# A change to a kernel

A Trainium2 kernel in raw Bass. Each change is traced through the code before it is run; then its result is given, and at the end why.

## The inputs

From the reference program:

~~~python
kernel_name = 'mk_adaln_d1_jaxref_r8_271a69'
~~~

The reference program's inputs, by name, type and shape:

~~~text
L0_attn_y_all: float32 [1, 2048, 128]
L0_attn_Wq: float32 [128, 128]
L0_attn_bq: float32 [128]
L0_attn_Wk: float32 [128, 128]
L0_attn_bk: float32 [128]
L0_attn_Wv: float32 [128, 128]
L0_attn_bv: float32 [128]
L0_attn_Wo: float32 [128, 128]
L0_attn_bo: float32 [128]
L0_ffn_w_router: float32 [128, 16]
L0_ffn_b_router: float32 [16]
L0_ffn_w1: float32 [512, 128]
L0_ffn_b1: float32 [512]
L0_ffn_w2: float32 [128, 512]
L0_ffn_b2: float32 [128]
L0_c: float32 [1, 128]
L0_wmod: float32 [128, 768]
~~~

## The kernel

This version passes the check below. Parts that the changes do not touch are left out, as marked.

~~~python
from contextlib import ExitStack
import concourse.bass as bass
from concourse import mybir
ALU = mybir.AluOpType
ACT = mybir.ActivationFunctionType
AX = mybir.AxisListType
F32 = mybir.dt.float32
F32R = mybir.dt.float32r
BF16 = mybir.dt.bfloat16
P = 128
GT = 4
GW = GT * P
EPS = 1e-5
FAR = -1e30
FURTHEST = 3e38
WAKE = 32
Q = 32
# ... lines 18 to 30 stand in the diff
z0 i0 i1 z10 i2 i3 i4 i5 z1 i6 i7 f0 i8 f1 i9 z2 z6 q0 z3 z4 z7 a0 a1 a2 a3 n1 p2 p1 p0 b0 q1 s0 s1 a4 a5 z5 s2 a6 s3 a7 n2 w0 a8 a9
w1 w2 w3 a10 a11 p4 z9 p6 z8 b1 q2 o0 n3 s4 a12 p5 a13 s5 s6 a14 s7 a15 a16 w4 s8 a17 w5 a18 s9 a19 q3 a20 s10
a21 w6 a22 s11 a23 w7 a24 w8 b2 w9 a25 w10 s12 a26 s13 a27 s14 w11 s15 a28 a29 w12 s16 o1 s17 s18 s19 a30 a31
s20 w13 s21 a32 w14 a33 s22 a34 w15 a35 s23 w16 a36 a37 w17 w18 a38 a39 n4 w19 w20 b3 w21 r0 w22 s24 s25 h0 z11
s26 w23 s27 s28 m0 s29 w24 n5 o2 s30 s31 h1 s32 r1 w25 w26 w27 h2 s33 w28 s34 w29 m1 w30 h3 n6 s35 s36 s37 r2
s38 w31 w32 w33 h4 w34 w35 w36 s39 m2 w37 w38 w39 h5 d0 o3 d1 d2 d3 h6 h7 d4 h8 d5 h9 d6 n7 d7 h10 r3 d8 h11 d9
# ... lines 37 to 46 stand in the diff
l19 l20 l21 p5 l22 z9 u3 l24 l25 l26 l27 l28 l29 l30 p6 l31 k0 l32 l33 k1 l34 l35 l36 k2 l37 l38 k3 k4 k5 p7 k6
k7 k8 k9 k10 k11 z12
"""
def adaln_attention_sparse_ffn(nc, x_in, wq_in, bq_in, wk_in, bk_in, wv_in, bv_in, wo_in, bo_in,
                               wr_in, br_in, w1_in, b1_in, w2_in, b2_in, c_in, wmod_in, out):
    _, T, D = x_in.shape
    HID = w1_in.shape[0]
    NBLK = wr_in.shape[1]
    TOPK = NBLK // 4
    BLK = HID // NBLK
    NT = T // P
    NG = T // GW
    NH = HID // P
# ... lines 60 to 62 left out
    QSCALE = float(D) ** -0.5
    assert D == P and wq_in.shape[1] == P and HID == GW and NG == 4
    chunk_of = [(g, r, c) for g in range(NG) for r in range(GT) for c in range(g + 1)]
    def chunk_no(g, r, c):
        return sum(GT * (k + 1) for k in range(g)) + r * (g + 1) + c
    def chunk_width(g, r, c):
        return GW if c < g else P * (r + 1)
    tile_of = [(g, j) for g in range(NG) for j in range(GT * (g + 1))]
    def tile_no(g, j):
        return sum(GT * (k + 1) for k in range(g)) + j
    from_col = [P * max(0, j - GT * g) for g, j in tile_of]
    TILES = len(tile_of)
    def whole(t):
        return from_col[t] == GW - P
    def vector_splits(t):
        return t in VECTOR_SPLITS
    def splits_to(t, by_vector):
# ... lines 80 to 90 stand in the diff
        for word in plan.split():
            steps[word[0]](int(word[1:]))
    with ExitStack() as ctx:
        def sb(name, shape, dt=F32):
            return ctx.enter_context(nc.sbuf_tensor(name, shape, dt))
        def sem(name):
            return ctx.enter_context(nc.semaphore(name))
        bank = [ctx.enter_context(nc.psum_tensor(f"bank{i}", [P, GW], F32)) for i in range(8)]
        score_bank = bank[0:3]
        turn_bank = bank[3:5]
        ctx_bank, norm_bank, proj_bank = bank[5], bank[6], bank[7]
        x = sb("x", [P, NT, D])
        xn1 = sb("xn1", [P, NG, GT, D])
        xn2 = sb("xn2", [P, 2, GT, D])
        z_hi, z_lo = sb("z_hi", [P, NT, D], F32R), sb("z_lo", [P, NT, D], F32R)
        zt_hi, zt_lo = sb("zt_hi", [P, T], F32R), sb("zt_lo", [P, T], F32R)
        g_hi, g_lo = sb("g_hi", [P, T], F32R), sb("g_lo", [P, T], F32R)
        h_hi, h_lo = sb("h_hi", [P, T], F32R), sb("h_lo", [P, T], F32R)
        p_last = sb("p_last", [P, P])
        p_full = sb("p_full", [P, 2, GW])
        p_hi, p_lo = sb("p_hi", [P, RING, GW], F32R), sb("p_lo", [P, RING, GW], F32R)
        ctx_sb = sb("ctx_sb", [P, GW])
# ... lines 113 to 119 stand in the diff
        bias_pad = sb("bias_pad", [P, 2, P])
        b1_row, br_row = sb("b1_row", [1, HID]), sb("br_row", [1, NBLK])
        bo_row, bo_gated = sb("bo_row", [1, P]), sb("bo_gated", [1, P])
        base = sb("base", [P, P])
        lift1, lift2 = sb("lift1", [P, P]), sb("lift2", [P, P])
# ... lines 125 to 127 left out
        x_due, hid_last = sb("x_due", [P, 2, P]), sb("hid_last", [P, NH, GW // 2])
        back = sb("back", [P, P + 1])
        w1 = sb("w1", [P, NH, P])
        w1_t = sb("w1_t", [P, HID])
        w2, w2_gated = sb("w2", [P, HID]), sb("w2_gated", [P, HID])
# ... lines 133 to 138 left out
        wmod = sb("wmod", [P, 6 * D])
# ... lines 140 to 142 left out
        silu = sb("silu", [P, 3])
# ... lines 144 to 156 left out
        mv = sb("mv", [P, 2, NT, 2])
        rstd = sb("rstd", [P, 2, NT])
# ... lines 159 to 164 left out
        shut, spread = sb("shut", [P, GW], BF16), sb("spread", [P, P], BF16)
# ... lines 166 to 173 left out
        x_in_s = [sem(f"x_loaded{g}") for g in range(NG)]
        c_in_s, mod1_in_s, mod2_in_s, wq_in_s, wk_in_s, wv_in_s, wo_in_s = (
            sem(n) for n in ("c_loaded", "wmod1_loaded", "wmod2_loaded", "wq_loaded", "wk_loaded", "wv_loaded", "wo_loaded"))
        bias_qk_in_s, bv_in_s, bo_in_s, w1_in_s, b1_in_s, w2_in_s, wr_in_s, b2_in_s = (
            sem(n) for n in ("bias_qk_loaded", "bv_loaded", "bo_loaded", "w1_loaded", "b1_loaded", "w2_loaded", "router_loaded", "b2_loaded"))
        x_first_s, first_applied = sem("x_first_loaded"), sem("first_applied")
        first_stats, first_power, first_turned, first_hi = (
            sem(n) for n in ("first_stats", "first_power", "first_turned", "first_hi"))
        pads_made = sem("pads_made")
        stored = [sem(f"stored{g}") for g in range(NG)]
        ident_made, copies_made, causal_made, future_made, unseen_made, warm_made, filler_made, base_made, ones_made, keys_made, spread_made = (
            sem(n) for n in ("ident_made", "copies_made", "causal_made", "future_made", "unseen_made", "warm_made", "filler_made", "base_made", "ones_made", "keys_made", "spread_made"))
        tanh_c_s, silu_s, mod_mm, mod_out, lift_s, gate_s = (
            sem(n) for n in ("tanh_c_s", "silu_s", "mod_mm", "mod_out", "lift_s", "gate_s"))
        wqk_mm, wqk_t_s, fold_mm, fold_hi_s, fold_lo_s = (
            sem(n) for n in ("wqk_mm", "wqk_t_s", "fold_mm", "fold_hi_s", "fold_lo_s"))
        wv_mm, wv_t_s, back_mm, ga_row_s, back_s, back_bias_s = (
            sem(n) for n in ("wv_mm", "wv_t_s", "back_mm", "ga_row_s", "back_s", "back_bias_s"))
        w1_turned, w1_t_s, w1_mm, w1_full_s, w1_bias_s, w1_hi_s, w1_lo_s = (
            sem(n) for n in ("w1_turned", "w1_t_s", "w1_mm", "w1_full_s", "w1_bias_s", "w1_hi_s", "w1_lo_s"))
        w2_turned, w2_hi_s, w2_lo_s, wr_mm, wr_full_s, wr_s = (
# ... lines 195 to 201 stand in the diff
        turn_mm, turn_out, first_max_mm, first_max = (sem(n) for n in ("turn_mm", "turn_out", "first_max_mm", "first_max"))
        scored, p_hi_s, p_full_s, p_bank_s = sem("scored"), sem("p_hi_s"), sem("p_full_s"), sem("p_bank_s")
        p_lo_pool, p_lo_dve, pv_done = sem("p_lo_pool"), sem("p_lo_dve"), sem("pv_done")
        ctx_out = sem("ctx_out")
        logits_mm, keys_s, chosen_s, chosen_turned, keep_s = (
            sem(n) for n in ("logits_mm", "keys_s", "chosen_s", "chosen_turned", "keep_s"))
        hid_hi_s, hid_lo_dve, hid_lo_pool = (sem(n) for n in ("hid_hi_s", "hid_lo_dve", "hid_lo_pool"))
        y_mm, y_out, y_turned, res_s = (sem(n) for n in ("y_mm", "y_out", "y_turned", "res_s"))
        w2_gated_s, gbb2_mm, gbb2_row_s, x_due_s = (sem(n) for n in ("w2_gated_s", "gbb2_mm", "gbb2_row_s", "x_due_s"))
        hid_last_s, row_mm, row_res_s = sem("hid_last_s"), sem("row_mm"), sem("row_res_s")
# ... lines 212 to 214 left out
        def grp(a, g):
            return a[:, g * GW:(g + 1) * GW]
        def tile(a, n):
            return a[:, n * P:(n + 1) * P]
# ... lines 219 to 224 left out
        def norm_half(n, first, second):
            return grp(first if n < NG else second, n % NG)
        def norm_applied(n):
# ... lines 228 to 230 left out
            return xn_by_act if by_act else xn_by_dve, sum(scalar_applies(k) == by_act for k in range(1, n + 1))
        def one_turn(g):
            return g in ONE_TURNS
# ... lines 234 to 237 left out
        def hid_lo_done(n):
            by_vector = vector_halves(n)
            return hid_lo_dve if by_vector else hid_lo_pool, sum(vector_halves(k) == by_vector for k in range(n + 1))
# ... lines 241 to 243 left out
        def hidden_to(t):
            return sum(hides(k) for k in range(t + 1))
# ... lines 246 to 250 left out
        def split_done(t):
            by_vector = vector_splits(t)
            return p_lo_dve if by_vector else p_lo_pool, splits_to(t, by_vector)
        def turned_bank(word, k=0):
# ... lines 255 to 268 stand in the diff
        back_cols, gate_cols = (norm_bank[:, k * P:(k + 1) * P] for k in (0, 1))
        up_bank, down_bank, router_cols = ctx_bank, ctx_bank, ctx_bank[:, 0:NBLK]
        def first_bank(i):
            return (norm_bank, turn_bank[1])[i]
        def y_bank(n):
            return (proj_bank, proj_bank, score_bank[1], proj_bank)[n]
        def result_bank(n):
            return (ctx_bank, score_bank[2], ctx_bank, score_bank[2])[n]
        def row_bank(i):
            return (norm_bank, score_bank[0])[i]
        def highest(g):
            return sums_bank(g)[:, GW // 2 + GT * NBLK:GW // 2 + GT * NBLK + GT]
        def sums_bank(g):
            return norm_bank if g < NG - 1 else score_bank[0]
        def store_row(queue, i):
# ... lines 284 to 290 stand in the diff
            def load(dst, src, done):
                sp.dma_start(dst, src).then_inc(done, 16)
            def load_column(n, src, done):
                load(cols[:, n:n + 1], src.rearrange("(p o) -> p o", o=1), done)
            def load_x(g):
                load(tokens(x, g), x_tiles[g], x_in_s[g])
            def load_bias(n, src, done):
                load(bias_pad[0:1, n, :], row(src), done)
# ... lines 299 to 305 left out
            load(wmod[:, 2 * D:], wmod_in[:, 2 * D:], mod2_in_s)
            load(w1[:], w1_in.rearrange("(p m) d -> p m d", p=P), w1_in_s)
            load(wv[:], wv_in, wv_in_s)
            load_x(2)
            load(w2[:], w2_in, w2_in_s)
# ... lines 311 to 315 left out
            load(b1_row[:], row(b1_in), b1_in_s)
            load(wr[:], wr_in, wr_in_s)
            load(br_row[:], row(br_in), wr_in_s)
            for n in range(NG):
# ... lines 320 to 326 stand in the diff
        @block.gpsimd
        def _(pool):
            steps = [0]
            def ahead(ins):
                steps[0] += 1
                ins.then_inc(pool_step, 1)
            def step(ins):
                ahead(ins)
                pool.wait_ge(pool_step, steps[0])
            def power(n):
                k, g = n // NG, n % NG
                t = slice(g * GT, g * GT + GT)
                pool.wait_ge(stats, n + 1)
                if scalar_applies(n):
                    ahead(pool.tensor_scalar(neg_mean[:, k, t], mv[:, k, t, 0], -1.0, None, ALU.mult))
                step(pool.tensor_scalar(rstd[:, k, t], mv[:, k, t, 1], EPS, None, ALU.add))
                last = pool.tensor_tensor(rstd[:, k, t], rstd[:, k, t], pow_half[:], ALU.pow)
                if scalar_applies(n):
                    step(last)
                    last = pool.tensor_tensor(mean_rstd[:, k, t], neg_mean[:, k, t], rstd[:, k, t], ALU.mult)
                last.then_inc(power_s, 1)
# ... lines 348 to 354 stand in the diff
                pool.tensor_tensor(tokens(z_lo, g), norm_rows(g), tokens(z_hi, g).bitcast(F32),
                                   ALU.subtract).then_inc(z_tok_s, 1)
            def gates():
                both = slice(GA, GB + 1)
                step(pool.tensor_scalar(half_sign[:], mod[:, both], 0.0, 0.5, ALU.is_ge, ALU.subtract))
                step(pool.tensor_tensor(gate[:, both], mod[:, both], half_sign[:], ALU.mult))
                step(pool.tensor_scalar(gate[:, both], gate[:, both], 4.0, 0.5, ALU.mult, ALU.max))
                step(pool.tensor_tensor(gate[:, both], gate[:, both], half_sign[:], ALU.mult))
                pool.tensor_scalar(ga_wide[:], ident[:], 0.0, gate[:, GA:GA + 1], ALU.mult, ALU.add).then_inc(gate_s, 1)
                pool.wait_ge(b2_in_s, 16)
                step(pool.tensor_scalar(gbb2[:], gate[:, GB:GB + 1], cols[:, B2:B2 + 1], None, ALU.mult))
                pool.tensor_scalar(gbb2_wide[:], ident[:], 0.0, gbb2[:], ALU.mult, ALU.add).then_inc(gate_s, 1)
            def prepare(i):
                if i == 0:
                    pool.memset(pow_half[:], -0.5)
                    step(pool.memset(ident[:], 0.0))
# ... lines 371 to 375 left out
                elif i == 1:
                    step(pool.memset(causal_full[:], 0.0))
                    step(pool.affine_select(out=causal_full[:], in_=causal_full[:], compare_op=ALU.is_ge, fill=FAR, base=0,
# ... lines 379 to 381 left out
                elif i == 7:
                    step(pool.memset(future[:], 0.0))
                    pool.affine_select(out=future[:, GW - P:], in_=future[:, GW - P:], compare_op=ALU.is_ge, fill=FAR, base=0,
                                       pattern=[[-1, P]], channel_multiplier=1).then_inc(future_made, 1)
                elif i == 8:
                    step(pool.memset(unseen[:], 0.0))
# ... lines 388 to 408 left out
                elif i == 13:
                    pool.wait_ge(ga_row_s, 1)
                    pool.wait_ge(bo_in_s, 16)
                    step(pool.tensor_tensor(bo_gated[:], bo_row[:], ga_row[0:1, :], ALU.mult))
                    pool.wait_ge(back_s, 1)
                    pool.tensor_tensor(back[0:1, 0:P], back[0:1, 0:P], bo_gated[:], ALU.add).then_inc(back_bias_s, 1)
                elif i == 4:
                    ahead(pool.memset(unchosen[:, :, NBLK:], 0.0))
                    step(pool.memset(spread_full[:], FAR))
                    step(pool.affine_select(out=spread_full[:], in_=spread_full[:], compare_op=ALU.is_ge, fill=0.0, base=0,
                                            pattern=[[1, P]], channel_multiplier=-PER))
                    step(pool.affine_select(out=spread_full[:], in_=spread_full[:], compare_op=ALU.is_ge, fill=0.0,
# ... lines 421 to 432 left out
            run(GPSIMD_PLAN, {"z": prepare, "j": first_half_power, "p": power, "u": token_halves, "l": split, "k": hidden_low})
        @block.scalar
        def _(act):
            act.dma_start(cols[:, C:C + 1], c_in.rearrange("o p -> p o")).then_inc(c_in_s, 16)
            act.dma_start(wmod[:, 0:2 * D], wmod_in[:, 0:2 * D]).then_inc(mod1_in_s, 16)
# ... lines 438 to 440 left out
            def prepare(i):
                if i == 0:
                    act.wait_ge(c_in_s, 16)
                    nc.scalar.activation(silu[:, 0:1], cols[:, C:C + 1], ACT.Identity, scale=0.5)
                    nc.scalar.activation(silu[:, 1:2], cols[:, C:C + 1], ACT.Tanh, scale=0.5).then_inc(tanh_c_s, 1)
                    act.wait_ge(tanh_c_s, 1)
                    nc.scalar.activation(silu[:, 2:3], silu[:, 1:2], ACT.Identity, scale=silu[:, 0:1],
                                         bias=silu[:, 0:1]).then_inc(silu_s, 1)
                elif i == 2:
                    act.wait_ge(mod_mm, 2)
                    nc.scalar.copy(lift1[:, 0:1], proj_bank[:, SA:SA + 1]).then_inc(lift_s, 1)
# ... lines 452 to 457 stand in the diff
                elif i == 4:
                    act.wait_ge(wv_mm, 1)
                    act.wait_ge(bv_in_s, 16)
                    nc.scalar.copy(wv_t[:, 1:], value_cols[:, 1:])
                    nc.scalar.activation(wv_t[:, 0:1], value_cols[:, 0:1], ACT.Identity, bias=cols[:, BV:BV + 1]).then_inc(wv_t_s, 1)
                elif i == 5:
                    act.wait_ge(back_mm, 1)
                    nc.scalar.copy(ga_row[:], gate_cols).then_inc(ga_row_s, 1)
                elif i == 6:
                    act.wait_ge(w1_turned, 1)
                    nc.scalar.copy(w1_t[:], up_bank[:]).then_inc(w1_t_s, 1)
                elif i == 11:
# ... lines 470 to 472 left out
                    nc.scalar.copy(lift2[:, 0:1], mod[:, SB_:SB_ + 1]).then_inc(lift_s, 1)
                elif i == 12:
                    act.wait_ge(wr_mm, 1)
                    nc.scalar.copy(wr_full[:], router_cols).then_inc(wr_full_s, 1)
                elif i == 9:
                    act.wait_ge(w1_mm, 1)
                    nc.scalar.copy(w1_full[:], up_bank[:]).then_inc(w1_full_s, 1)
                elif i == 7:
                    act.wait_ge(w1_bias_s, 1)
                    nc.scalar.copy(w1t_hi[:], w1_full[:]).then_inc(w1_hi_s, 1)
                elif i == 13:
                    act.wait_ge(w2_in_s, 16)
                    act.wait_ge(gate_s, 1)
                    nc.scalar.activation(w2_gated[:], w2[:], ACT.Identity, scale=gate[:, GB:GB + 1]).then_inc(w2_gated_s, 1)
                elif i == 14:
                    act.wait_ge(gbb2_mm, 1)
                    nc.scalar.copy(gbb2_row[:], proj_bank[:, 0:P]).then_inc(gbb2_row_s, 1)
                elif i == 15:
                    store_row(act, 0)
                elif i == 8:
                    act.wait_ge(w2_turned, 1)
                    nc.scalar.copy(w2_full[:], down_bank[:])
                    nc.scalar.copy(w2t_hi[:], down_bank[:]).then_inc(w2_hi_s, 1)
            def apply(n):
# ... lines 497 to 502 left out
                for i in range(GT):
                    t = n % NG * GT + i
                    last = nc.scalar.activation(norm_rows(n)[:, i, 1:], x[:, t, 1:], ACT.Identity,
                                                bias=mean_rstd[:, k, t:t + 1], scale=rstd[:, k, t:t + 1])
                last.then_inc(xn_by_act, 1)
            def first_high(i):
                half = slice(i * GW // 2, (i + 1) * GW // 2)
                act.wait_ge(xt_mm if i else first_turned, 1)
                nc.scalar.copy(zt_hi[:, half], first_bank(i)[:, 0:GW // 2]).then_inc(nt_hi_s if i else first_hi, 1)
            def norm_high(n):
                act.wait_ge(xt_mm, n + 1)
                nc.scalar.copy(norm_half(n, zt_hi, h_hi), norm_bank[:]).then_inc(nt_hi_s, 1)
# ... lines 515 to 530 stand in the diff
            def exps(t):
                s, w = t % RING, from_col[t]
                src = score_bank[t % SCORE_BANKS][:, w:]
                if hides(t):
                    act.wait_ge(score_hid, hidden_to(t))
# ... lines 536 to 539 left out
                if whole(t):
                    nc.scalar.activation(p_last[:], src, ACT.Exp).then_inc(p_hi_s, 1)
                    return
                nc.scalar.activation(p_hi[:, s, w:], src, ACT.Exp).then_inc(p_hi_s, 1)
                if vector_splits(t):
                    nc.scalar.activation(src, src, ACT.Exp).then_inc(p_bank_s, 1)
                else:
# ... lines 547 to 549 left out
                    nc.scalar.activation(p_full[:, n % 2, w:], src, ACT.Exp).then_inc(p_full_s, 1)
            def ctx_copy(g):
                act.wait_ge(pv_done, tile_no(g + 1, 0))
                if g >= 1:
                    act.wait_ge(*filled(f"o{g - 1}", 1))
                nc.scalar.copy(ctx_sb[:], ctx_bank[:]).then_inc(ctx_out, 1)
            def keep_copy(g):
                act.wait_ge(chosen_turned, g + 1)
                if g in shut_by_tensor:
                    nc.scalar.copy(shut[:], norm_bank[:, 0:GW // 2].bitcast(BF16)).then_inc(keep_s, 1)
                else:
                    keeps, chose = grp(keep, g), norm_bank[:, 0:GW // 2].bitcast(BF16)
# ... lines 562 to 564 left out
                    nc.scalar.copy(keeps, chose).then_inc(keep_s, 1)
            def hidden(n):
                by_tensor = n // NH in shut_by_tensor
                act.wait_ge(*(filled if by_tensor else emptied)(f"h{n}"))
                if n >= NH:
                    act.wait_ge(y_mm, n - NH + 1)
                if by_tensor:
                    half = GW // 2
                    nc.scalar.activation(hid_hi[:, n % NH, 0:half], turned_bank(f"h{n}")[:, 0:half], ACT.Relu).then_inc(hid_hi_s, 1)
                    nc.scalar.activation(hid_last[:, n % NH, :], turned_bank(f"h{n}")[:, half:], ACT.Relu).then_inc(hid_last_s, 1)
                    return
                nc.scalar.copy(hid_hi[:, n % NH, :], hid_full[:, n % 2, :]).then_inc(hid_hi_s, 1)
            def y_copy(n):
                g, part = n, result_part(n)
                act.wait_ge(y_mm, NH * (n + 1))
                if n == 0:
                    act.wait_ge(gate_s, 2)
# ... lines 582 to 588 stand in the diff
            steps = [0]
            def step(ins):
                steps[0] += 1
                ins.then_inc(dve_step, 1)
                dve.wait_ge(dve_step, steps[0])
            def norm_stats(n):
                k, g = n // NG, n % NG
                s = slice(g * GT, (g + 1) * GT)
# ... lines 597 to 602 left out
                step(last)
                for i in range(GT):
                    last = nc.vector.bn_aggr(mv[:, k, g * GT + i, :], st[:, k, g * GT + i, :])
                last.then_inc(stats, 1)
            def first_stat(i):
                dve.wait_ge(x_in_s[0] if i else x_first_s, 16)
                for t in (2 * i, 2 * i + 1):
                    last = nc.vector.bn_stats(st[:, 0, t, :], x[:, t, :])
# ... lines 611 to 617 stand in the diff
                    dve.wait_ge(ones_made, 1)
                for t in (2 * i, 2 * i + 1):
                    nc.vector.tensor_scalar(norm_rows(0)[:, t, 1:], x[:, t, 1:], mv[:, 0, t, 0:1],
                                            rstd[:, 0, t:t + 1], ALU.subtract, ALU.mult).then_inc(first_applied, 1)
            def apply(n):
                dve.wait_ge(power_s, n + 1)
                for i in range(GT):
                    t = n * GT + i
                    last = nc.vector.tensor_scalar(norm_rows(n)[:, i, 1:], x[:, t, 1:], mv[:, 0, t, 0:1],
                                                   rstd[:, 0, t:t + 1], ALU.subtract, ALU.mult)
                last.then_inc(xn_by_dve, 1)
            def first_low(i):
                half = slice(i * GW // 2, (i + 1) * GW // 2)
                dve.wait_ge(nt_hi_s if i else first_hi, 1)
                last = nc.vector.tensor_tensor(zt_lo[:, half], first_bank(i)[:, 0:GW // 2], zt_hi[:, half].bitcast(F32),
# ... lines 633 to 639 left out
            def q_low(g):
                dve.wait_ge(q_hi_s, g + 1)
                nc.vector.tensor_tensor(grp(g_lo, g), proj_bank[:], grp(g_hi, g).bitcast(F32),
                                        ALU.subtract).then_inc(q_lo_s, 1)
            def row_max(k):
                g, r, c = chunk_of[k]
                n, w = g * GT + r, chunk_width(g, r, c)
                top = nmax[:, g, Q * r:Q * r + 1]
# ... lines 648 to 653 left out
                src = turned_bank(f"a{k}")[:, 0:w]
                dve.wait_ge(*filled(f"a{k}"))
                if c < g:
                    nc.vector.tensor_reduce(cmax[:, n, c:c + 1], src, AX.X, ALU.max, negate=True).then_inc(turn_out, 1)
                    return
                if masked_by_tensor(g):
                    last = nc.vector.tensor_reduce(cmax[:, n, c:c + 1], src, AX.X, ALU.max, negate=True)
                else:
                    dve.wait_ge(future_made, 1)
                    last = nc.vector.tensor_tensor_reduce(out=src, in0=src, in1=future[:, GW - w:], scale=-1.0, scalar=FURTHEST,
                                                          op0=ALU.add, op1=ALU.min, accum_out=cmax[:, n, c:c + 1])
                last.then_inc(turn_out, 1)
                if r == GT - 1:
                    dve.wait_ge(*emptied(f"a{k}"))
# ... lines 668 to 674 stand in the diff
                if one_turn(g):
                    for r in range(GT):
                        last = nc.vector.tensor_copy(tile(g_lo, g * GT + r)[0:1, :], src[Q * r:Q * r + 1, 0:P])
                else:
                    last = nc.vector.tensor_copy(grp(g_lo, g)[0:1, :], src[0:1, :])
                last.then_inc(turn_out, 1)
            def hide(t):
                w = from_col[t]
                later = score_bank[t % SCORE_BANKS][:, w:w + P]
# ... lines 684 to 686 left out
                nc.vector.tensor_tensor(later, later, unseen[:], ALU.add).then_inc(score_hid, 1)
            def split(t):
                s, w = t % RING, from_col[t]
                dve.wait_ge(p_bank_s, splits_to(t, True))
                nc.vector.tensor_tensor(p_lo[:, s, w:], score_bank[t % SCORE_BANKS][:, w:], p_hi[:, s, w:].bitcast(F32),
                                        ALU.subtract).then_inc(p_lo_dve, 1)
            def attention_out(g):
                for half in range(2):
                    src = turned_bank(f"o{g}", half)[:].rearrange("p (i d) -> p i d", i=2)
                    t = g * GT + 2 * half
                    dve.wait_ge(*filled(f"o{g}", half))
                    step(nc.vector.reciprocal(rden[:, t:t + 2], src[:, :, P]))
                    for i in range(2):
                        last = nc.vector.scalar_tensor_tensor(out=x[:, t + i, :], in0=src[:, i, 0:P],
                                                              scalar=rden[:, t + i:t + i + 1], in1=x[:, t + i, :],
                                                              op0=ALU.mult, op1=ALU.add)
                    last.then_inc(turn_out, 1)
            def logits(g):
                sums = sums_bank(g)[:, 0:GT * 2 * NBLK].rearrange("p (i s e) -> p i s e", i=GT, s=2)
                dve.wait_ge(logits_mm, g + 1)
                if g in SWUNG:
                    for i in range(GT):
                        last = nc.vector.transpose(swung_sums[Q * i:Q * i + Q].rearrange("p b s e -> p (b s e)"),
                                                   norm_bank[0:Q, i * P:(i + 1) * P])
                    step(last)
# ... lines 712 to 714 left out
                logit = sums_bank(g)[:, GW // 2:GW // 2 + GT * NBLK].rearrange("p (i e) -> p i e", i=GT)
# ... lines 716 to 718 left out
                step(nc.vector.tensor_reduce(lmax[:], logit, AX.X, ALU.max))
                most = lmax[:].rearrange("p (i o) -> p i o", o=1).broadcast_to([P, GT, NBLK])
                nc.vector.scalar_tensor_tensor(out=keys[:, :, 0:NBLK], in0=most, scalar=UNDER, in1=logit, op0=ALU.add,
                                               op1=ALU.max).then_inc(keys_s, 1)
            def choose(g):
# ... lines 724 to 726 left out
                step(last)
                for i in range(GT):
                    last = nc.vector.match_replace(marked[:, i, :], top8[:, i, :], keys[:, i, :], FURTHEST)
                step(last)
# ... lines 731 to 738 left out
            def hidden(n):
                g = n // NH
                dve.wait_ge(*filled(f"h{n}"))
# ... lines 742 to 745 left out
                nc.vector.scalar_tensor_tensor(out=hid_full[:, n % 2, :], in0=turned_bank(f"h{n}")[:], scalar=0.0,
                                               in1=grp(keep, g), op0=ALU.max, op1=ALU.mult).then_inc(turn_out, 1)
            def hidden_low(n):
                m = n % NH
                dve.wait_ge(hid_hi_s, n + 1)
                if n // NH in shut_by_tensor:
                    part = result_part(NG - 1)
                    dve.wait_ge(hid_last_s, n % NH + 1)
                    nc.vector.scalar_tensor_tensor(out=hid_lo[:, m, part], in0=turned_bank(f"h{n}")[:, part], scalar=0.0,
                                                   in1=hid_hi[:, m, part].bitcast(F32), op0=ALU.max,
                                                   op1=ALU.subtract).then_inc(hid_lo_dve, 1)
                    return
                nc.vector.tensor_tensor(hid_lo[:, m, :], hid_full[:, n % 2, :], hid_hi[:, m, :].bitcast(F32),
# ... lines 759 to 768 stand in the diff
                    dve.wait_ge(mod_mm, 1)
# ... lines 770 to 778 stand in the diff
                                                   in1=fold_hi[:].bitcast(F32), op0=ALU.mult,
                                                   op1=ALU.subtract).then_inc(fold_lo_s, 1)
                elif i == 5:
                    dve.wait_ge(ga_row_s, 1)
                    nc.vector.tensor_tensor(back[:, 0:P], back_cols, ga_row[:], ALU.mult).then_inc(back_s, 1)
                elif i == 6:
# ... lines 785 to 787 left out
                    nc.vector.tensor_tensor(bias, bias, dealt(b1_row[:]), ALU.add).then_inc(w1_bias_s, 1)
                elif i == 10:
                    dve.wait_ge(mod_mm, 3)
                    nc.vector.tensor_copy(mod[:, 2:6], score_bank[0][:, 2:6])
                    nc.vector.tensor_scalar(one_cb[:], score_bank[0][:, CB:CB + 1], 1.0, None, ALU.add).then_inc(mod_out, 1)
            def row_finish(i):
# ... lines 794 to 802 stand in the diff
            nc.vector.memset(xn1[:, :, :, 0:1], 1.0).then_inc(ones_made, 1)
            step(nc.vector.memset(back[:, P:P + 1], 0.0))
            nc.vector.memset(back[0:1, P:P + 1], 1.0)
            nc.vector.memset(xn2[:, :, :, 0:1], 1.0)
# ... lines 807 to 809 left out
            step(nc.vector.tensor_copy(base[:], ident[:]))
# ... lines 811 to 813 left out
            run(VECTOR_PLAN, {"z": prepare, "j": first_stat, "a": first_apply, "v": apply, "u": first_low, "g": norm_stats, "n": norm_low, "q": q_low, "s": row_max, "b": shift,
                              "i": hide, "l": split, "x": attention_out, "m": logits, "c": choose, "h": hidden, "k": hidden_low, "f": finish, "t": row_finish})
        @block.tensor
        def _(pe):
            mm = nc.tensor.matmul
            def three(dst, w_hi, w_lo, m_hi, m_lo, hi_wait=None, lo_wait=None, start=True, stop=True):
                if hi_wait:
                    pe.wait_ge(*hi_wait)
                mm(dst, w_hi, m_hi, start=start, stop=False)
                mm(dst, w_lo, m_hi, start=False, stop=False)
                if lo_wait:
                    pe.wait_ge(*lo_wait)
                return mm(dst, w_hi, m_lo, start=False, stop=stop)
# ... lines 827 to 833 stand in the diff
                pe.wait_ge(*norm_applied(n))
                if n < NG:
                    pe.wait_ge(nt_lo_s, n)
                    if n == 1:
# ... lines 838 to 856 left out
            def project_q(g):
                if g == 0:
                    pe.wait_ge(fold_hi_s, 1)
                    pe.wait_ge(nt_hi_s, 1)
                    mm(proj_bank[:], fold_hi[:], grp(zt_hi, 0), start=True, stop=False)
                    pe.wait_ge(fold_lo_s, 1)
                    mm(proj_bank[:], fold_lo[:], grp(zt_hi, 0), start=False, stop=False)
                    pe.wait_ge(nt_lo_s, 1)
                    mm(proj_bank[:], fold_hi[:], grp(zt_lo, 0), start=False, stop=True).then_inc(q_mm, 1)
                    return
                pe.wait_ge(q_lo_s, g)
                three(proj_bank[:], fold_hi[:], fold_lo[:], grp(zt_hi, g), grp(zt_lo, g),
                      (nt_hi_s, g + 1), (nt_lo_s, g + 1)).then_inc(q_mm, 1)
            def find_max(k):
                g, r, c = chunk_of[k]
                w = chunk_width(g, r, c)
                if g > 0:
                    dst = turned_bank(f"a{k}")
                    turn_free(f"a{k}")
                else:
                    dst = first_max_bank(r)
# ... lines 878 to 887 left out
            def turn_max(g):
                dst = turned_bank(f"b{g}")
# ... lines 890 to 892 left out
                else:
                    pe.wait_ge(nmax_s, g)
# ... lines 895 to 900 left out
            def first_passes(t):
                g, j = tile_of[t]
                w = from_col[t]
                dst = score_bank[t % SCORE_BANKS]
# ... lines 905 to 918 left out
            def score(t):
                g, j = tile_of[t]
                w = from_col[t]
                dst = score_bank[t % SCORE_BANKS]
                if t not in SCORED_AHEAD:
                    first_passes(t)
                if j == 0:
                    pe.wait_ge(q_lo_s, g + 1)
# ... lines 927 to 932 left out
            def weigh(t):
# ... lines 934 to 943 left out
                if whole(t):
                    pe.wait_ge(p_hi_s, t + 1)
                    mm(ctx_bank[:, w:], norm_rows(g)[:, GT - 1, :], p_last[:], start=False, stop=True).then_inc(pv_done, 1)
# ... lines 947 to 949 left out
            def project_out(g):
# ... lines 951 to 954 left out
                for half in range(2):
                    dst = turned_bank(f"o{g}", half)
# ... lines 957 to 961 left out
            def router(g):
                halves = wr_halves[:].rearrange("p s e -> p (s e)")
                if g in SWUNG:
# ... lines 965 to 969 left out
                    mm(norm_bank[0:Q, :], halves, grp(h_lo, g), start=False, stop=True).then_inc(logits_mm, 1)
# ... lines 971 to 996 left out
            def hidden(n):
                g, m = n // NH, n % NH
                dst = turned_bank(f"h{n}")
# ... lines 1000 to 1012 left out
            def shut_channels(n):
                pe.wait_ge(keep_s, n // NH + 1)
                mm(turned_bank(f"h{n}")[:], spread[:], shut[:], start=False, stop=True).then_inc(turn_mm, 1)
            def down_rows(i):
                t = i * P
                for m in range(NH):
                    pe.wait_ge(hid_last_s, m + 1)
                    last = mm(row_bank(i)[:, 0:P], hid_last[:, m, t:t + P], tile(w2_full, m), start=(m == 0), stop=(m == NH - 1))
                last.then_inc(row_mm, 1)
            def down(n):
                k, m = n // NH, n % NH
                g, part = k, result_part(k)
                if m == 0:
                    if k == 0:
                        pe.wait_ge(w2_lo_s, 1)
                        pe.wait_ge(q_lo_s, NG)
# ... lines 1029 to 1033 left out
                three(y_bank(k)[:, part], tile(w2t_hi, m), tile(w2t_lo, m), hid_hi[:, m, part], hid_lo[:, m, part],
                      (hid_hi_s, NH * g + m + 1), hid_lo_done(NH * g + m), start=(m == 0),
                      stop=(m == NH - 1)).then_inc(y_mm, 1)
            def turn_y(n):
                g, part = n, result_part(n)
# ... lines 1039 to 1045 left out
                for i in range(part.start // P, part.stop // P):
                    last = nc.tensor.transpose(tile(result_bank(n), i), tile(y_sb[:, g % 2], i), ident[:])
                last.then_inc(y_turned, 1)
            def prepare(i):
                if i == 0:
# ... lines 1051 to 1057 stand in the diff
                    pe.wait_ge(wq_in_s, 16)
                    mm(score_bank[1][:, 0:P], wq[:], lift1[:], start=False, stop=True).then_inc(wqk_mm, 1)
                    pe.wait_ge(wk_in_s, 16)
                    mm(score_bank[2][:, 0:P], wk[:], lift1[:], start=False, stop=True).then_inc(wqk_mm, 1)
                elif i == 10:
                    pe.wait_ge(ident_made, 1)
                    pe.wait_ge(bias_qk_in_s, 32)
                    mm(score_bank[1][:, 0:P], bias_pad[:, BQ, :], ident[:], start=True, stop=False)
                    mm(score_bank[2][:, 0:P], bias_pad[:, BK, :], ident[:], start=True, stop=False)
                elif i == 2:
                    pe.wait_ge(wqk_t_s, 2)
                    mm(score_bank[0][:, 0:P], wq_t[:], wk_t[:], start=True, stop=True).then_inc(fold_mm, 1)
                elif i == 3:
                    pe.wait_ge(mod2_in_s, 16)
                    pe.wait_ge(fold_lo_s, 1)
                    for n in range(2, 6):
                        last = mm(score_bank[0][:, n:n + 1], tile(wmod, MOD_TILE[n]), silu[:, 2:3], start=True, stop=True)
                    last.then_inc(mod_mm, 1)
                elif i == 4:
                    pe.wait_ge(wv_in_s, 16)
                    pe.wait_ge(nt_lo_s, 1)
                    mm(value_cols, wv[:], lift1[:], start=True, stop=True).then_inc(wv_mm, 1)
                elif i == 5:
# ... lines 1081 to 1084 left out
                    mm(back_cols, wv_t[:], wo[:], start=True, stop=True)
                    nc.tensor.transpose(gate_cols, ga_wide[:], ident[:]).then_inc(back_mm, 1)
                elif i == 6:
                    pe.wait_ge(w1_in_s, 16)
                    pe.wait_ge(ident_made, 1)
                    for m in range(NH):
                        last = nc.tensor.transpose(tile(up_bank, m), w1[:, m, :], ident[:])
                    last.then_inc(w1_turned, 1)
                elif i == 7:
                    pe.wait_ge(w1_t_s, 1)
                    pe.wait_ge(lift_s, 3)
                    mm(up_bank[:], lift2[:], w1_t[:], start=True, stop=True).then_inc(w1_mm, 1)
# ... lines 1097 to 1102 left out
                elif i == 11:
                    pe.wait_ge(gate_s, 2)
                    pe.wait_ge(q_lo_s, NG)
                    nc.tensor.transpose(proj_bank[:, 0:P], gbb2_wide[:], ident[:]).then_inc(gbb2_mm, 1)
                elif i == 9:
# ... lines 1108 to 1110 left out
                    mm(router_cols, lift2[:], wr[:], start=True, stop=True).then_inc(wr_mm, 1)
# ... lines 1112 to 1141 left out
~~~

## The check

Each version is built for the chip and then run in the instruction-level simulator with its race detector on. The run must end, and the outputs must be finite and agree with the reference within bounds. A version can fail by a data race, a semaphore race, a deadlock, NaN or inf, wrong values, a read of memory that it has not written, or a refusal by the build. The simulator fills memory that was never written with NaN and refuses most reads of bytes that still belong to an earlier tile.

## Change 1, to the kernel above

~~~diff
--- before.py
+++ after.py
@@ -18,13 +18,12 @@
 RING = 6
 SCORE_BANKS = 3
 VECTOR_SPLITS = ()
-SCALAR_NORMS = (1, 2, 3, 4, 5, 6, 7)
+SCALAR_NORMS = (2, 3, 4, 5, 6, 7)
 VECTOR_HALVES = ()
 HIDES_FROM = 1
 ONE_TURNS = (1, 2, 3)
 SWUNG = (0, 1, 2)
 UNDER = -87.33
-SHIFT_SCALAR = (0, 1, 2, 3)
 SCORED_AHEAD = (0, 1, 2, 4, 5, 6)
 FIRST_MAXES = ("a0", "a1", "a2", "a3")
 TENSOR_PLAN = """
@@ -37,10 +36,16 @@
 d10 m3 y0 h12 v12 h13 v13 y1 d11 h14 v14 h15 v15 d12 d13 y2 d14 d15 t0 y3 t1
 """
 SCALAR_PLAN = """
-z0 z2 j0 z1 j1 z3 q0 z6 z11 z4 u0 a1 n1 b0 z9 a2 q1 e0 z5 e1 e2 n2 u1 e3 c0 z13 z12 a3 z8 b1 q2 e4 n3 u2 e5 e6 e7 e8 q3 e9 e10 e11 b2 e12 e13 c1 u3 e14 e15 e16 z7 e17 e18 e19 e20 a4 e21 n4 e22 e23 b3 a5 e24 e25 e26 c2 m0 e27 e28 e29 n5 e30 h0 e31 e32 a6 h1 e33 m1 e34 n6 e35 e36 e37 z14 h2 h3 e38 e39 c3 h4 m2 h5 y0 h6 h7 a7 h8 n7 h9 y1 h10 m3 h11 h12 h13 y2 h14 h15 y3 z15
+z0 z2 j0 z1 j1 z3 q0 z6 z11 z4 n1 z9 a2 q1 e0 z5 e1 e2 n2 e3 c0 z13 z12 a3 z8 q2 e4 n3 e5 e6 e7 e8 q3 e9 e10 e11
+e12 e13 c1 e14 e15 e16 z7 e17 e18 e19 e20 a4 e21 n4 e22 e23 a5 e24 e25 e26 c2 m0 e27 e28 e29 n5 e30 h0 e31 e32
+a6 h1 e33 m1 e34 n6 e35 e36 e37 z14 h2 h3 e38 e39 c3 h4 m2 h5 y0 h6 h7 a7 h8 n7 h9 y1 h10 m3 h11 h12 h13 y2 h14
+h15 y3 z15
 """
 VECTOR_PLAN = """
-j0 j1 z1 a0 z2 a1 u0 z3 u1 g1 z10 g2 s0 s1 s2 s3 q0 n1 g3 s4 s5 z5 s6 s7 q1 s8 s9 s10 s11 n2 x0 s12 s13 s14 q2 s15 s16 n3 s17 i8 s18 s19 i9 s20 s21 i10 s22 s23 s24 i11 s25 z6 s26 s27 q3 s28 s29 g4 x1 g5 s30 i20 s31 s32 s33 s34 s35 i21 s36 s37 i22 s38 s39 n4 i23 m0 c0 h0 x2 n5 g6 h1 m1 c1 n6 i36 h2 h3 i37 m2 i38 c2 i39 h4 h5 x3 g7 h6 h7 h8 h9 n7 h10 m3 c3 h11 f0 k12 k13 f1 k14 k15 f2 f3 t0 t1
+j0 j1 z1 a0 z2 a1 u0 z3 u1 g1 z10 g2 v1 s0 s1 s2 s3 q0 n1 b0 g3 s4 s5 z5 s6 s7 q1 s8 s9 s10 s11 n2 b1 x0 s12 s13
+s14 q2 s15 s16 n3 s17 i8 s18 s19 i9 s20 s21 i10 s22 s23 s24 i11 b2 s25 z6 s26 s27 q3 s28 s29 g4 x1 g5 s30 i20
+s31 s32 s33 s34 s35 i21 s36 s37 i22 s38 s39 n4 i23 b3 m0 c0 h0 x2 n5 g6 h1 m1 c1 n6 i36 h2 h3 i37 m2 i38 c2 i39
+h4 h5 x3 g7 h6 h7 h8 h9 n7 h10 m3 c3 h11 f0 k12 k13 f1 k14 k15 f2 f3 t0 t1
 """
 GPSIMD_PLAN = """
 z0 z1 j0 j1 z4 u0 p1 z7 p2 z6 z8 l0 l1 l2 z13 p3 u1 z11 u2 l4 l5 l6 l7 l8 l9 z10 l10 l12 l13 l14 l15 l16 l17 l18 p4
@@ -80,11 +85,11 @@
         return sum(vector_splits(k) == by_vector and not whole(k) for k in range(t + 1))
     def scalar_applies(n):
         return n in SCALAR_NORMS
-    turn_of, turns = {}, []
+    turn_of, turns = {}, 0
     for word in TENSOR_PLAN.split():
         if word[0] in "aboh" and word not in FIRST_MAXES:
-            turn_of[word] = len(turns)
-            turns += [word] * (2 if word[0] == "o" else 1)
+            turn_of[word] = turns
+            turns += 2 if word[0] == "o" else 1
     def result_part(g):
         return slice(0, GW if g < NG - 1 else GW // 2)
     def run(plan, steps):
@@ -113,7 +118,7 @@
         hid_full = sb("hid_full", [P, 2, GW])
         hid_hi, hid_lo = sb("hid_hi", [P, NH, GW], F32R), sb("hid_lo", [P, NH, GW], F32R)
         y_sb = sb("y_sb", [P, 2, GW])
-        res = sb("res", [P, 2, GW])
+        res = sb("res", [P, NG, GW])
         future, unseen = sb("future", [P, GW]), sb("unseen", [P, P])
         wq, wk, wv, wo = (sb(n, [P, P]) for n in ("wq", "wk", "wv", "wo"))
         wq_t, wk_t, wv_t = (sb(n, [P, P]) for n in ("wq_t", "wk_t", "wv_t"))
@@ -195,7 +200,7 @@
             sem(n) for n in ("w2_turned", "w2_hi_s", "w2_lo_s", "wr_mm", "wr_full_s", "wr_s"))
         stats, power_s = sem("stats"), sem("power_s")
         xn_by_act, xn_by_dve = sem("xn_by_act"), sem("xn_by_dve")
-        nmax_s, shift_s, score_hid = sem("nmax_s"), sem("shift_s"), sem("score_hid")
+        nmax_s, score_hid = sem("nmax_s"), sem("score_hid")
         dve_step, pool_step = sem("dve_step"), sem("pool_step")
         xt_mm, nt_hi_s, nt_lo_s, z_hi_s, z_tok_s = (sem(n) for n in ("xt_mm", "nt_hi_s", "nt_lo_s", "z_hi_s", "z_tok_s"))
         q_mm, q_hi_s, q_lo_s = sem("q_mm"), sem("q_hi_s"), sem("q_lo_s")
@@ -255,14 +260,8 @@
             return turn_bank[(turn_of[word] + k) % 2]
         def filled(word, k=0):
             return turn_mm, turn_of[word] + k + 1
-        def shifted_by_scalar(word):
-            return word[0] == "b" and int(word[1:]) in SHIFT_SCALAR
-        def turn_emptied(n):
-            if shifted_by_scalar(turns[n]):
-                return shift_s, 1 + SHIFT_SCALAR.index(int(turns[n][1:]))
-            return turn_out, sum(not shifted_by_scalar(word) for word in turns[:n + 1])
         def emptied(word, k=0):
-            return turn_emptied(turn_of[word] + k)
+            return turn_out, turn_of[word] + k + 1
         def first_max_bank(k):
             return (score_bank[2], score_bank[1], turn_bank[0], turn_bank[1])[k]
         value_cols = norm_bank[:, 0:P]
@@ -284,7 +283,7 @@
             t = GT // 2 + i
             queue.wait_ge(row_res_s, i + 1)
             queue.dma_start(out_tiles[NG - 1][:, t:t + 1, :],
-                            res[:, (NG - 1) % 2, t * P:(t + 1) * P].rearrange("p (i d) -> p i d", d=D)).then_inc(stored[NG - 1], 16)
+                            res[:, NG - 1, t * P:(t + 1) * P].rearrange("p (i d) -> p i d", d=D)).then_inc(stored[NG - 1], 16)
         block = ctx.enter_context(nc.Block())
         @block.sync
         def _(sp):
@@ -320,7 +319,7 @@
                 g, part = n, result_part(n)
                 sp.wait_ge(res_s, n + 1)
                 sp.dma_start(out_tiles[g][:, part.start // P:part.stop // P, :],
-                             res[:, g % 2, part].rearrange("p (i d) -> p i d", d=D)).then_inc(stored[g], 16)
+                             res[:, g, part].rearrange("p (i d) -> p i d", d=D)).then_inc(stored[g], 16)
             store_row(sp, 1)
             for g in range(NG):
                 sp.wait_ge(stored[g], 16 if g < NG - 1 else 48)
@@ -348,7 +347,6 @@
             def first_half_power(i):
                 t = slice(2 * i, 2 * i + 2)
                 pool.wait_ge(stats if i else first_stats, 1)
-                step(pool.tensor_scalar(rstd[:, 0, t], mv[:, 0, t, 1], EPS, None, ALU.add))
                 pool.tensor_tensor(rstd[:, 0, t], rstd[:, 0, t], pow_half[:, 0:2], ALU.pow).then_inc(power_s if i else first_power, 1)
             def token_halves(g):
                 pool.wait_ge(z_hi_s, g + 1)
@@ -452,6 +450,8 @@
                 elif i == 1:
                     act.wait_ge(wqk_mm, 1)
                     nc.scalar.copy(wq_t[:], score_bank[1][:, 0:P]).then_inc(wqk_t_s, 1)
+                    act.wait_ge(wqk_mm, 2)
+                    nc.scalar.copy(wk_t[:], score_bank[2][:, 0:P]).then_inc(wqk_t_s, 1)
                 elif i == 3:
                     act.wait_ge(fold_mm, 1)
                     nc.scalar.activation(fold_hi[:], score_bank[0][:, 0:P], ACT.Identity, scale=QSCALE).then_inc(fold_hi_s, 1)
@@ -515,16 +515,6 @@
             def q_high(g):
                 act.wait_ge(q_mm, g + 1)
                 nc.scalar.copy(grp(g_hi, g), proj_bank[:]).then_inc(q_hi_s, 1)
-            def shift(g):
-                act.wait_ge(*filled(f"b{g}"))
-                act.wait_ge(q_lo_s, g + 1)
-                src = turned_bank(f"b{g}")
-                if one_turn(g):
-                    for r in range(GT):
-                        last = nc.scalar.copy(tile(g_lo, g * GT + r)[0:1, :], src[Q * r:Q * r + 1, 0:P])
-                else:
-                    last = nc.scalar.copy(grp(g_lo, g)[0:1, :], src[0:1, :])
-                last.then_inc(shift_s, 1)
             def token_high(g):
                 act.wait_ge(*norm_applied(g))
                 nc.scalar.copy(tokens(z_hi, g), norm_rows(g)).then_inc(z_hi_s, 1)
@@ -582,7 +572,7 @@
                 elif n >= 2:
                     act.wait_ge(y_turned, g - 1)
                 nc.scalar.activation(y_sb[:, g % 2, part], y_bank(n)[:, part], ACT.Identity, bias=gbb2[:]).then_inc(y_out, 1)
-            run(SCALAR_PLAN, {"z": prepare, "j": first_high, "a": apply, "n": norm_high, "q": q_high, "b": shift, "u": token_high, "e": exps, "c": ctx_copy,
+            run(SCALAR_PLAN, {"z": prepare, "j": first_high, "a": apply, "n": norm_high, "q": q_high, "u": token_high, "e": exps, "c": ctx_copy,
                               "m": keep_copy, "h": hidden, "y": y_copy})
         @block.vector
         def _(dve):
@@ -611,7 +601,9 @@
                 step(last)
                 for t in (2 * i, 2 * i + 1):
                     last = nc.vector.bn_aggr(mv[:, 0, t, :], st[:, 0, t, :])
-                last.then_inc(stats if i else first_stats, 1)
+                step(last)
+                t = slice(2 * i, 2 * i + 2)
+                nc.vector.tensor_scalar(rstd[:, 0, t], mv[:, 0, t, 1], EPS, None, ALU.add).then_inc(stats if i else first_stats, 1)
             def first_apply(i):
                 dve.wait_ge(power_s if i else first_power, 1)
                 if i == 0:
@@ -668,7 +660,6 @@
                     tops = nmax[:, g, 0:P].rearrange("p (r o) -> p r o", r=GT)[:, :, 0]
                     nc.vector.tensor_reduce(tops, tokens(cmax, g)[:, :, 0:g + 1], AX.X, ALU.min).then_inc(nmax_s, 1)
             def shift(g):
-                assert g not in SHIFT_SCALAR
                 dve.wait_ge(*filled(f"b{g}"))
                 dve.wait_ge(q_lo_s, g + 1)
                 src = turned_bank(f"b{g}")
@@ -759,10 +750,8 @@
                                         ALU.subtract).then_inc(hid_lo_dve, 1)
             def finish(n):
                 g, part = n, result_part(n)
-                if g >= 2:
-                    dve.wait_ge(stored[g - 2], 16)
                 dve.wait_ge(y_turned, n + 1)
-                nc.vector.tensor_tensor(res[:, g % 2, part], result_bank(n)[:, part],
+                nc.vector.tensor_tensor(res[:, g, part], result_bank(n)[:, part],
                                         tokens(x, g).rearrange("p i d -> p (i d)")[:, part], ALU.add).then_inc(res_s, 1)
             def prepare(i):
                 if i == 1:
@@ -770,9 +759,6 @@
                     dve.wait_ge(base_made, 1)
                     nc.vector.scalar_tensor_tensor(out=lift1[:, 1:], in0=base[:, 1:], scalar=score_bank[0][:, CA:CA + 1],
                                                    in1=base[:, 1:], op0=ALU.mult, op1=ALU.add).then_inc(lift_s, 1)
-                elif i == 2:
-                    dve.wait_ge(wqk_mm, 2)
-                    nc.vector.tensor_copy(wk_t[:], score_bank[2][:, 0:P]).then_inc(wqk_t_s, 1)
                 elif i == 3:
                     dve.wait_ge(fold_hi_s, 1)
                     nc.vector.scalar_tensor_tensor(out=fold_lo[:], in0=score_bank[0][:, 0:P], scalar=QSCALE,
@@ -794,9 +780,8 @@
                 t = GT // 2 + i
                 if i == 0:
                     dve.wait_ge(x_due_s, 1)
-                    dve.wait_ge(stored[NG - 3], 16)
                 dve.wait_ge(row_mm, i + 1)
-                nc.vector.tensor_tensor(res[:, (NG - 1) % 2, t * P:(t + 1) * P], row_bank(i)[:, 0:P], x_due[:, i, :],
+                nc.vector.tensor_tensor(res[:, NG - 1, t * P:(t + 1) * P], row_bank(i)[:, 0:P], x_due[:, i, :],
                                         ALU.add).then_inc(row_res_s, 1)
             nc.vector.memset(filler[:], 0.0).then_inc(filler_made, 1)
             nc.vector.memset(warm[:, 0:1], 0.0).then_inc(warm_made, 1)
@@ -827,7 +812,7 @@
             def turn_free(word, k=0):
                 n = turn_of[word] + k
                 if n >= 2:
-                    pe.wait_ge(*turn_emptied(n - 2))
+                    pe.wait_ge(turn_out, n - 1)
                 else:
                     pe.wait_ge(first_max, 3 + n)
             def turn_norm(n):
@@ -1051,7 +1036,7 @@
                     pe.wait_ge(silu_s, 1)
                     pe.wait_ge(mod1_in_s, 16)
                     for n, dst in ((CA, score_bank[0]), (SA, proj_bank)):
-                        mm(dst[:, n:n + 1], tile(wmod, n), silu[:, 2:3], start=True, stop=True).then_inc(mod_mm, 1)
+                        mm(dst[:, n:n + P], tile(wmod, n), silu[:, 2:3].to_broadcast([P, P]), start=True, stop=True).then_inc(mod_mm, 1)
                 elif i == 1:
                     pe.wait_ge(lift_s, 2)
                     pe.wait_ge(ones_made, 1)
~~~

### Trace

1. Hunks in order.
 - Constants: `SCALAR_NORMS` loses 1 and `SHIFT_SCALAR` goes.
 - Plans: `SCALAR_PLAN` and `VECTOR_PLAN` are rewritten. `TENSOR_PLAN` and `GPSIMD_PLAN` appear only as context.
 - `turns` becomes a count.
 - `res` goes from `[P, 2, GW]` to `[P, NG, GW]`, with its users in the store, `finish` and `row_finish`.
 - `shift_s`, `turn_emptied` and `shifted_by_scalar` go; `emptied` uses `turn_out` only, and so does `turn_free` from turn 2 on.
 - `first_half_power` loses the EPS add, and `first_stat` on the vector queue gains it.
 - Scalar `prepare(1)` gains the copy of `wk_t`; vector `prepare(2)` loses it.
 - Scalar `shift` goes, along with its "b" key.
 - The waits on `stored` go from `finish` and `row_finish`.
 - Tensor `prepare(0)` writes `dst[:, n:n + P]` from a broadcast column.

2. Turn bookkeeping. Does the vector queue empty turns in the tensor queue's order, as `turn_out, turn_of[word] + k + 1` now requires? The tensor plan, with `FIRST_MAXES` left out, gives b0, a4, a5, a6 to a11, b1, o0, a12. So b0 is turn 0, a4 is turn 1, a11 is turn 8, b1 is turn 9, o0 is turns 10 and 11, and a12 is turn 12. The vector plan gives b0, s4, s5, s6 to s11, b1, x0, s12. Further on, tensor a24 b2 a25 meets vector s24 b2 s25, and tensor a39 b3 h0 meets vector s39 b3 h0. The two orders match. `turn_free` waits for `turn_out` at n - 1, which is the count once turn n - 2 is emptied.

3. `res`. Group g now has its own slot. `finish(3)` writes `res[:, 3, 0:256]`, and `row_finish` writes columns 256 to 383 and 384 to 511. No slot is used twice, so the removed waits on `stored` guarded a reuse that no longer exists. The growth is 4096 bytes per partition; lines with allocations are left out, so the total cannot be formed.

4. EPS move. In `first_stat`, `step(last)` waits for the second `bn_aggr` before `tensor_scalar(rstd[:, 0, t], mv[:, 0, t, 1], EPS, ...)` reads `mv`. That write increments `first_stats` or `stats`, and the pool waits on it before its `pow`. The operand `pow_half` was set in pool z0, ahead of a `step`, with z1 between. This closes.

5. `wk_t`. The scalar queue waits for `wqk_mm` 2, then copies bank 2. `wqk_t_s` still reaches 2 for tensor z2. The vector plan still names z2, and the printed `prepare` chain no longer has a branch for it at that place, so the word does nothing there. No wait loses its increment.

6. Broadcast matmul. The output is 128 columns starting at CA in bank 0 and at SA in `proj_bank`, and every column carries the same product. Readers take column CA or SA only. The later fold matmul writes `score_bank[0][:, 0:P]` with `start=True` after `wqk_t_s` 2, which sits behind the vector read that sets `lift_s`. The TensorE page of the Trainium skill allows a moving operand up to 128×512, so 128 columns fit. Whether `to_broadcast` is a name of the builder is not settled by the printed lines; elsewhere the code writes `broadcast_to`.

7. Norm 1 moves to the vector queue. `norm_applied(1)` now gives `xn_by_dve` at 1, and v1 is in the new `VECTOR_PLAN` after g2. v1 runs `dve.wait_ge(power_s, n + 1)`, which is `power_s` at 2. Pool j1 gives the first increment and pool p1 the second. p1 no longer computes `mean_rstd` for group 0's successor, and the vector form reads `mv` and `rstd` only. So v1 hangs on p1 being reached.

8. Is p1 reached? `GPSIMD_PLAN` starts `z0 z1 j0 j1 z4 u0 p1 z7 p2`. The word u0 is `token_halves(0)`, which begins `pool.wait_ge(z_hi_s, g + 1)`, that is `z_hi_s` at 1. The printed writer of `z_hi` is the scalar queue's `token_high`: `nc.scalar.copy(tokens(z_hi, g), norm_rows(g)).then_inc(z_hi_s, 1)`, run by scalar words u0 to u3.
 - The old `SCALAR_PLAN` has `z4 u0 a1 n1`, `n2 u1`, `n3 u2` and `c1 u3`.
 - The new one reads `z6 z11 z4 n1 z9 a2`, `e2 n2 e3`, `n3 e5` and `c1 e14`.
 - No u word is left, though the key `"u": token_high` stays in the dictionary.

9. Does another queue take over the increment? The vector dictionary maps "u" to `first_low`, which writes `zt_lo`, not `z_hi`. No added line of the diff increments `z_hi_s`. An unseen line that already did so would have been counted alongside the scalar copies before the change, and the wait values `g + 1` fit exactly one increment per group. So `z_hi_s` stays at 0.

10. Following the stall with numbers. Pool stops at u0 with `z_hi_s` 0 of 1, after j1 has set `power_s` to 1. p1 is behind it, so `power_s` never reaches 2. The vector queue stops at v1, ahead of s0 to s3, q0 and all the rest. `xn_by_dve` stays below 1, so the tensor queue cannot pass `pe.wait_ge(*norm_applied(n))` for n1. Then `xt_mm` never reaches 2, and the scalar queue stops at n1 in `norm_high(1)`. The sync queue waits for `res_s` 1, which only vector `finish` gives. No queue can move.

11. Weighing. The stall holds on every schedule, because the increment is issued nowhere in the new plan. It comes before any use of `z_hi` as data, so no bad value reaches an output. The remaining risks are a build refusal over `to_broadcast` or over SBUF space, and neither has a printed line behind it. The forecast is a deadlock: the pool waits on `z_hi_s` for ever, and the vector, tensor and scalar queues wait behind it.

Verdict before the run: it deadlocks (chance of passing: 4 in 100).

### Result

The version deadlocked.

~~~text
DeadlockException: Deadlock detected!
simulate(): machine quiescent with 25 timeline(s) still parked — deadlock:
  core 0 I-115: parked on SemWait { wait: SyncWait { sync_type: semaphore, id: 182, ant_name: Some("z_hi_s"), wait_mode: sem_ge_imm, wait_value: Some(1), wait_reg: None }, receive_overhead_ns: 35 }
  core 0 I-1281: parked on SemWait { wait: SyncWait { sync_type: semaphore, id: 174, ant_name: Some("xn_by_dve"), wait_mode: sem_ge_imm, wait_value: Some(1), wait_reg: None }, receive_overhead_ns: 12 }
  core 0 I-346: parked on SemWait { wait: SyncWait { sync_type: semaphore, id: 179, ant_name: Some("xt_mm"), wait_mode: sem_ge_imm, wait_value: Some(2), wait_reg: None }, receive_overhead_ns: 8 }
[cut]
~~~

## Trying a fix

Steps 8 to 10 found this. The message, cut after three waits, shows I-115 on `z_hi_s` 1, I-1281 on `xn_by_dve` 1 and I-346 on `xt_mm` 2. `SCALAR_PLAN` needs its four u words back, with u0 ahead of n1, which sits on the waiting chain.

~~~diff
--- before.py
+++ after.py
@@ -37,6 +37,6 @@
 """
 SCALAR_PLAN = """
-z0 z2 j0 z1 j1 z3 q0 z6 z11 z4 n1 z9 a2 q1 e0 z5 e1 e2 n2 e3 c0 z13 z12 a3 z8 q2 e4 n3 e5 e6 e7 e8 q3 e9 e10 e11
-e12 e13 c1 e14 e15 e16 z7 e17 e18 e19 e20 a4 e21 n4 e22 e23 a5 e24 e25 e26 c2 m0 e27 e28 e29 n5 e30 h0 e31 e32
+z0 z2 j0 z1 j1 z3 q0 z6 z11 z4 u0 n1 z9 a2 q1 e0 z5 e1 e2 n2 u1 e3 c0 z13 z12 a3 z8 q2 e4 n3 u2 e5 e6 e7 e8 q3 e9 e10 e11
+e12 e13 c1 u3 e14 e15 e16 z7 e17 e18 e19 e20 a4 e21 n4 e22 e23 a5 e24 e25 e26 c2 m0 e27 e28 e29 n5 e30 h0 e31 e32
 a6 h1 e33 m1 e34 n6 e35 e36 e37 z14 h2 h3 e38 e39 c3 h4 m2 h5 y0 h6 h7 a7 h8 n7 h9 y1 h10 m3 h11 h12 h13 y2 h14
 h15 y3 z15
~~~

u0 now gives `z_hi_s` 1 before scalar n1 waits, so pool reaches p1, `power_s` reaches 2 and v1 can run. The other words return to their former places, giving four increments for pool u0 to u3. The run got past the build, which settles `to_broadcast` and the larger `res`. What remains is a race or a later stall around the moved shifts or norm 1, hidden by the early stop; the printed orders match, so a pass is likely. Chance of passing: 88 in 100.

The patched version passed the check.

The pass confirms that the four u words supply the missing `z_hi_s` increments; the patched version was not run on a chip. The patch cures the fault and gives up no part of the change. No run tested a u word alone: u0 answers the reported wait, while u1 to u3 answer the pool's waits at 2, 3 and 4. Their exact places are not shown to be the only ones that work.

## Why change 1 failed

The rule comes from the code: a wait needs an increment that some queue issues, and issues without itself waiting behind that wait. The kernel before the change met both halves with `z4 u0 a1 n1` on the scalar queue and with later u words for the other groups. A chip would hang too (not run): the Trainium skill's page on debugging hangs names unsatisfiable semaphore waits as a usual cause.

The trace in hindsight. Step 8 decided it by comparing the words of the plans, and step 10 gave the chain with the values the message prints.

Step 7 has a false phrase: the vector form "reads `mv` and `rstd` only". It also reads `x[:, t, 1:]`; the conclusion is unaffected.

The turn numbers of step 2 recount correctly, from b0 at 0 to a12 at 12, as do the 4096 bytes of step 3. Step 9 argued about unseen lines; the message confirms that no increment arrived.

The first run settles step 6's doubt over `to_broadcast` and step 3's over space: the simulator was reached, so the build refused neither. The patched version keeps both and passes.

To carry over. When per-engine order strings are rewritten, compare the old and new word sets of each engine, and for every dropped word find the semaphore it incremented and who still waits on it. A dictionary key that remains does not show that its word is still issued.
